# A change to a kernel

A Trainium2 kernel in raw Bass. Each change is traced through the code before it is run; then its result is given, and at the end why.

## The inputs

From the reference program:

~~~python
kernel_name = 'mk_sandwich_d1_jaxref_r8_2fe901'
~~~

The reference program's inputs, by name, type and shape:

~~~text
L0_attn_x: float32 [1, 2048, 128]
L0_attn_Wq: float32 [128, 128]
L0_attn_Wk: float32 [128, 128]
L0_attn_Wv: float32 [128, 128]
L0_attn_gq: float32 [8]
L0_attn_gk: float32 [8]
L0_attn_Wo: float32 [128, 128]
L0_attn_bo: float32 [128]
L0_attn_ln_w: float32 [128]
L0_attn_ln_b: float32 [128]
L0_ffn_ln_gamma: float32 [128]
L0_ffn_ln_beta: float32 [128]
L0_ffn_router_w: float32 [128, 8]
L0_ffn_gate_up_w: float32 [8, 128, 1024]
L0_ffn_down_w: float32 [8, 512, 128]
L0_ffn_shared_gate_up_w: float32 [128, 256]
L0_ffn_shared_down_w: float32 [128, 128]
~~~

## The kernel

This version passes the check below. Parts that the changes do not touch are left out, as marked.

~~~python
from contextlib import ExitStack
import concourse.bass as bass
from concourse import mybir
P = 128
T = 2048
D = 128
H = 16
HD = D // H
SLOTS = 4
G = 4
NG = H // G
TB = 512
SUB = TB // P
NB = T // TB
ST = T // P
E = 8
F = 512
FC = F // P
NQKV = 3 * D + H
NT = 15
NU = NT + 1
WE = 2 * F + FC * D
GS, DS = 3, 5
ROUNDS = NG * ST
LAG = 3
THRESH, SHARP, EPS, NORM_EPS = 0.29514, 15.0, 1e-5, 1e-12
QK_SCALE = 64.0
RSQRT_MAGIC = 1597463007.0
F32 = mybir.dt.float32
F32R = mybir.dt.float32r
F16 = mybir.dt.float16
BF16 = mybir.dt.bfloat16
I32 = mybir.dt.int32
U32 = mybir.dt.uint32
ALU = mybir.AluOpType
ACT = mybir.ActivationFunctionType
AX_X = mybir.AxisListType.X
LOW_SLOT, HIGH_AGAIN, LOW_AGAIN = (1, 2), (2, 1), (3, 3)
C_ID, C_MA, C_MB, C_IO = 0, P, 2 * P, 3 * P
C_FULL, C_UPTO, C_TILE = C_IO + E, C_IO + E + SUB, C_IO + E + SUB + E * E
V_LNW, V_LNB, V_GAM, V_BET, V_GQ, V_GK, V_BO = 0, 1, 2, 3, 4, 5, 5 + HD
V_GROW, V_BROW = V_BO + D, V_BO + 2 * D
NCONST, NVEC = C_TILE + NT, 5 + HD + 3 * D
K_IDENT, K_UNDER, K_ONES = 0, P, 2 * P
S_X, S_W, S_D, S_HI, S_LO, S_SIG, S_PROD, S_OUT, S_GAM, S_BET, S_RX = range(11)
X_TOP, HID_BITS = 14, 22
OUT_ROUND, TURN_ROUND, ROUTE_ROUND, RANK_ROUND, SHARED_ROUND = 1, 8, 9, 11, 14
SUM_ROUND, FINISH_ROUND = 17, 19
FIRST_UNIT, LAST_UNIT = 22, 57
PROJECT_ROUND = LAST_UNIT + LAG + 1
GATE_ROUNDS = (ST - 1, 2 * ST - 1, 3 * ST - 1, LAST_UNIT + LAG)
MAX_ROUND, BOUND_ROUND, SCALE_ROUND, SPLIT_ROUND = 17, 26, 29, 33
PROLOGUE = [("tokens", 0), ("project", 0), ("square", 0), ("tokens", 1), ("project", 1), ("high", 0),
# ... lines 54 to 56 left out
WIDE_FROM = 9
def score_pair(n):
    return (n - 2 * WIDE_FROM) % 3 if n >= 2 * WIDE_FROM else n % 2
def scores_before(n):
    return max([m + 1 for m in range(max(n - 40, 0), n) if score_pair(m) == score_pair(n)], default=0)
def unit_round(u, part):
    if u == 0:
        return (SHARED_ROUND, FIRST_UNIT - 1, SHARED_ROUND + 1)[part]
    return FIRST_UNIT + (3 * (u - 1) + part) * (LAST_UNIT + 1 - FIRST_UNIT) // (3 * NT)
def build(nc, x, wqkv, vecs, consts, ident16, wo, router, gu, down, out):
    ctx = ExitStack()
    with ctx:
        def sb(name, shape, dt=F32):
            return ctx.enter_context(nc.sbuf_tensor(name, shape, dt))
        def sem(name):
            return ctx.enter_context(nc.semaphore(name))
        const_sb = sb("const_sb", [P, NCONST])
        vec_sb = sb("vec_sb", [P, NVEC])
        id16 = sb("id16", [P, 3 * P], F16)
        wo_sb = sb("wo_sb", [P, NG, D])
        rw_sb = sb("rw_sb", [P, E])
        hid_hi = sb("hid_hi", [P, LAG, TB], F16)
        hid_lo = sb("hid_lo", [P, LAG, TB], F16)
        vg = sb("vg", [P, ST, H, HD])
        qT = sb("qT", [P, NG, TB], F16)
        coll = sb("coll", [P, NG, TB])
        gate_q = sb("gate_q", [P, TB])
# ... lines 84 to 89 left out
        tok = sb("tok", [P, SUB, D])
        xn_hi = sb("xn_hi", [P, TB], F16)
        xn_lo = sb("xn_lo", [P, TB], F16)
        xrow = sb("xrow", [P, SUB, 2 * D], F16)
        xT = sb("xT", [P, 3, 2 * P], F16)
        gu_ring = sb("gu_ring", [P, GS, 4 * F], F16)
        dn_ring = sb("dn_ring", [P, DS, 2 * FC * D], F16)
        gu_shared = sb("gu_shared", [P, 4 * P], F16)
        dn_shared = sb("dn_shared", [P, 2 * D], F16)
        y_tok = sb("y_tok", [P, 2, SUB, D])
        wmax = sb("wmax", [P, 2, E + 1])
# ... lines 101 to 120 left out
        hot = sb("hot", [P, 2, SUB, E])
        mask = sb("mask", [P, SUB, E], F16)
        full = sb("full", [P, E, SUB])
        tiles = sb("tiles", [P, E])
# ... lines 125 to 132 left out
        tilef = sb("tilef", [P, NT])
        tile_e = sb("tile_e", [P, NT], I32)
        work = sb("work", [P, E * WE + 3 * P])
        gate_c = [work[:, n * TB:(n + 1) * TB] for n in (0, 1)]
        prod = [work[:, n * TB:(n + 1) * TB] for n in (2, 3)]
        sg = [work[:, n * TB:(n + 1) * TB] for n in (4, 5)]
        hid = [work[:, n * TB:(n + 1) * TB] for n in (6, 7)]
        x1 = [work[:, n * TB:(n + 1) * TB].rearrange("p (s d) -> p s d", s=SUB) for n in (8, 9)]
        acc, result, xa = [work[:, n * TB:(n + 1) * TB].rearrange("p (s d) -> p s d", s=SUB) for n in (10, 11, 12)]
        xnT = work[:, 13 * TB:14 * TB]
        y_out = work[:, 14 * TB:14 * TB + NT * D].rearrange("p (n d) -> p n d", d=D)
        xg = work[:, 18 * TB:18 * TB + NT * D].bitcast(F16).rearrange("p (n d) -> p n d", d=2 * D)
        def gu_in(e):
            return work[:, e * WE:e * WE + (2 * F if e < E else 2 * P)]
        def down_in(e):
            return work[:, e * WE + 2 * F:(e + 1) * WE] if e < E else work[:, e * WE + 2 * P:e * WE + 3 * P]
        kT = sb("kT", [P, NG, T], F16)
        res = sb("res", [P, 2, G, TB])
        NQK = 2 * SUB * H
        with ExitStack() as pro_ctx:
            def scratch(name, shape, dt=F32):
                return pro_ctx.enter_context(nc.sbuf_tensor(name, shape, dt))
            x_sb = scratch("x_sb", [P, ST, D])
            w_qkv = scratch("w_qkv", [P, NQKV])
            w_scaled = scratch("w_scaled", [P, 2 * D + H])
            lnb_all = scratch("lnb_all", [P, P])
            ssq = scratch("ssq", [P, NQK])
            rn = scratch("rn", [P, NQK])
            rn_t = scratch("rn_t", [P, NQK])
            gk_prod = scratch("gk_prod", [P, H, HD])
            gk_s = scratch("gk_s", [P, SUB * H])
            pwork = scratch("pwork", [P, 12 * TB])
        hT = pwork[:, 0:TB]
        raw = [m.rearrange("p (s n) -> p s n", s=SUB)
               for m in (pwork[:, TB:TB + SUB * NQKV], coll[:].rearrange("p g t -> p (g t)")[:, 0:SUB * NQKV])]
        heads = [m[:, :, 0:2 * D].rearrange("p s (n d) -> p s n d", d=HD) for m in raw]
        q_out = y_tok[:].rearrange("p n s d -> p (n s d)").bitcast(F16).rearrange("p (g t) -> p g t", g=NG)
        sq = pwork[:, 6 * TB:8 * TB].rearrange("p (n d) -> p n d", d=HD)
        split = pwork[:, 8 * TB:12 * TB].bitcast(F16).rearrange(
            "p (w n s d) -> p w n s d", w=2, s=SLOTS, d=HD)
        q_dram = nc.dram_tensor("q_dram", (NB, P, NG, TB), F16).ap()
        gu_dram = nc.dram_tensor("gu_dram", (E, P, 4 * F), F16).ap()
        dn_dram = nc.dram_tensor("dn_dram", (E, P, 2 * FC * D), F16).ap()
        bound_dram = nc.dram_tensor("bound_dram", (P * 3,), F32).ap()
        xs_dram = nc.dram_tensor("xs_dram", (NT * P, 2 * D), F16).ap()
        ys_dram = nc.dram_tensor("ys_dram", (NT * P, D), F32).ap()
        S = ctx.enter_context(nc.psum_tensor("S", [P, G, TB], F32))
        AV = ctx.enter_context(nc.psum_tensor("AV", [P, TB], F32))
        GB = ctx.enter_context(nc.psum_tensor("GB", [P, TB], F32))
        UO = ctx.enter_context(nc.psum_tensor("UO", [P, 2, TB], F32))
        UB, OB = UO[:, 0, :], UO[:, 1, :]
        ident = const_sb[:, C_ID:C_ID + P]
        iota = const_sb[:, C_IO:C_IO + E]
        def col(n):
            return vec_sb[:, n:n + 1]
# ... lines 188 to 196 left out
        bound_ready = sem("bound_ready")
        bound_saved = sem("bound_saved")
        in_bounds = sem("in_bounds")
        scales = sem("scales")
        scaled = sem("scaled")
        weights_split = sem("weights_split")
        weights_saved = [sem(f"weights_saved{n}") for n in range(GS)]
        mask_ready = sem("mask_ready")
        rank_mm = sem("rank_mm")
        slot_ready = sem("slot_ready")
        tile_ready = sem("tile_ready")
        row_ready = sem("row_ready")
        scattered = sem("scattered")
        tiles_in = [sem(f"tiles_in{n}") for n in range(3)]
        tile_mm = sem("tile_mm")
        tile_turned = sem("tile_turned")
        gu_loaded = [sem(f"gu_loaded{n}") for n in range(GS)]
        dn_loaded = [sem(f"dn_loaded{n}") for n in range(DS)]
        y_ready = sem("y_ready")
        y_saved = sem("y_saved")
        y_gathered = sem("y_gathered")
        setup = sem("setup")
        pro = sem("pro")
        h_ready = sem("h_ready")
        hT_mm = sem("hT_mm")
        hT_ready = sem("hT_ready")
        qkv_mm = sem("qkv_mm")
        raw_ready = sem("raw_ready")
        sq_ready = sem("sq_ready")
        unit_ready = sem("unit_ready")
        hi_ready = sem("hi_ready")
        lo_ready = sem("lo_ready")
        repeated = sem("repeated")
        vg_ready = sem("vg_ready")
        qk_tr = sem("qk_tr")
        qk_copied = sem("qk_copied")
        q_saved = sem("q_saved")
# ... lines 234 to 236 left out
        sig_done = sem("sig_done")
        av_mm = sem("av_mm")
        gateb_mm = sem("gateb_mm")
        gateb_copied = sem("gateb_copied")
# ... lines 241 to 247 left out
        twt_ready = sem("twt_ready")
        gate_mm = sem("gate_mm")
        up_mm = sem("up_mm")
        gate_clipped = sem("gate_clipped")
        prod_ready = sem("prod_ready")
        sg_ready = sem("sg_ready")
        hid_ready = sem("hid_ready")
        hid_high = sem("hid_high")
        hid_split = sem("hid_split")
        down_mm = sem("down_mm")
        out_ready = sem("out_ready")
        out_saved = sem("out_saved")
        def late(i):
            return i == NB
        def gate_bank(i, u):
            return S[:, 0, :] if late(i) and u % 2 else GB[:]
        def up_bank(i, u):
            return (S[:, 1, :] if u % 2 else UB) if late(i) else GB[:]
        def shared_bank(i):
            return UB if late(i) else GB[:]
        def y_bank(i, u):
            return ((OB if u % 2 else AV[:]) if late(i) else GB[:])[:, 0:D]
        def tile_bank(i, t):
            return S[:, 2 + t % 2, :].bitcast(F16)[:, 0:2 * P] if late(i) else GB[:].bitcast(F16)[:, (2 + t % 2) * 2 * P:(3 + t % 2) * 2 * P]
        def turned_with(u):
            return (0, 1) if u == 0 else tuple(range(u + 1, min(u + 2, NT)))
        def turned_until(u):
            return min(u + 2, NT)
        def tile_group(t):
            return 0 if t < 2 else 1 if t < 8 else 2
        def scale(n):
            return scl[:, n:n + 1]
        def score_banks(i, k, half):
            pair = score_pair(2 * (i * ROUNDS + k) + half)
            return UO[:] if pair == 2 else S[:, 2 * pair:2 * pair + 2, :]
        def turned_bank(b, n):
            dst = (q_out if b else qT[:]) if n < 2 else kT[:, :, b * TB:(b + 1) * TB]
            return dst[:, 2 * (n % 2):2 * (n % 2) + 2, :], (UB, OB)[n % 2].bitcast(F16).rearrange("p (g t) -> p g t", g=2)
        def rsqrt(link, v, y, t):
            link(nc.vector.tensor_scalar(t.bitcast(I32), v.bitcast(I32), 1, None, ALU.logical_shift_right))
            link(nc.vector.tensor_scalar(y.bitcast(I32), t.bitcast(I32), -1.0, RSQRT_MAGIC, ALU.mult, ALU.add))
            link(nc.vector.tensor_tensor(t, y, y, ALU.mult))
            link(nc.vector.tensor_tensor(t, t, v, ALU.mult))
            link(nc.vector.scalar_tensor_tensor(out=t, in0=t, scalar=-10.0 / 3, in1=t, op0=ALU.add, op1=ALU.mult))
            link(nc.vector.scalar_tensor_tensor(out=y, in0=t, scalar=5.0, in1=y, op0=ALU.add, op1=ALU.mult))
            link(nc.vector.scalar_tensor_tensor(out=t, in0=y, scalar=-0.5 * 0.375 ** 3, in1=y, op0=ALU.mult, op1=ALU.mult))
            link(nc.vector.tensor_tensor(t, t, v, ALU.mult))
            link(nc.vector.scalar_tensor_tensor(out=y, in0=t, scalar=1.5 * 0.375, in1=y, op0=ALU.add, op1=ALU.mult))
        class Steps:
            def __init__(self, eng, s, base):
                self.eng, self.s, self.base, self.n = eng, s, base, 0
            def count(self, ins):
                self.n += 1
                ins.then_inc(self.s, 1)
            def after(self, n):
                self.eng.wait_ge(self.s, self.base + n)
            def __call__(self, ins, alone=False):
                self.count(ins)
                self.eng.wait_ge(self.s, self.base + self.n)
                if alone:
                    self.eng.memset(pause[:], 0.0)
        def wait(eng, s, value):
            if not isinstance(value, int) or value > 0:
                eng.wait_ge(s, value)
        block = ctx.enter_context(nc.Block())
        @block.sync
        def _(sp):
# ... lines 315 to 319 left out
            for e in range(E + 1):
                sp.dma_start(gu_in(e), gu[:, e * 2 * F:e * 2 * F + (2 * F if e < E else 2 * P)]).then_inc(in_weights[e // 3], 16)
                sp.dma_start(down_in(e), down[:, e * FC * D:(e + 1) * FC * D if e < E else e * FC * D + D]).then_inc(in_weights[e // 3], 16)
            sp.wait_ge(cleared, 1)
            sp.dma_start(xs_dram.rearrange("(n p) d -> p n d", p=P),
                         gu_ring[:].rearrange("p n d -> p (n d)")[:, 0:NT * 2 * D].rearrange("p (n d) -> p n d", d=2 * D)).then_inc(xs_cleared, 16)
            for b in range(NB):
                sp.wait_ge(qk_copied, 4 * b + 2)
                sp.dma_start(q_dram[b], q_out if b else qT[:]).then_inc(q_saved, 16)
            def stage(i, g):
                sp.wait_ge(gateb_mm, i * NG + g + 1)
                sp.wait_ge(score_mm, 2 * (i * ROUNDS + (g + 1) * ST))
                sp.dma_start(qT[:, g, :], q_dram[i + 1, :, g, :]).then_inc(q_staged[g], 16)
            def residual(i):
                wait(sp, out_ready, i - 2)
                sp.dma_start(x1[i % 2], x[:, (i - 1) * SUB:i * SUB, :]).then_inc(in_x1, 16)
            def save_weights(e):
                sp.wait_ge(weights_split, e + 1)
                sp.dma_start(gu_dram[e], gu_ring[:, e % GS, :]).then_inc(weights_saved[e % GS], 16)
                sp.dma_start(dn_dram[e], dn_ring[:, e % GS, :]).then_inc(weights_saved[e % GS], 16)
            def load_weights(i, t):
                m = (i - 1) * NT + t
                e = sp.value_load(tile_e[0:1, t:t + 1], min_val=0, max_val=E - 1)
                if m >= GS:
                    n = m - GS
                    sp.wait_ge(up_mm, n // NT * NU + n % NT + 2)
                sp.dma_start(gu_ring[:, m % GS, :], gu_dram[bass.ds(e, 1)].rearrange("o p n -> p (o n)")).then_inc(gu_loaded[m % GS], 16)
                if m >= DS:
                    n = m - DS
                    sp.wait_ge(down_mm, n // NT * NU + n % NT + 2)
                sp.dma_start(dn_ring[:, m % DS, :], dn_dram[bass.ds(e, 1)].rearrange("o p n -> p (o n)")).then_inc(dn_loaded[m % DS], 16)
            def load_tiles(i, n):
                t0, t1 = ((0, 2), (2, 8), (8, NT))[n]
                if n == 0:
                    sp.wait_ge(scattered, i * 2 * SUB * 16)
                    wait(sp, tile_mm, (i - 1) * NT)
                sp.dma_start(xg[:, t0:t1, :], xs_dram[t0 * P:t1 * P, :].rearrange("(n p) d -> p n d", p=P)).then_inc(tiles_in[n], 16)
            def save_y(i, t):
                if t == 0:
                    wait(sp, y_gathered, (i - 1) * 2 * SUB * 16)
                sp.wait_ge(y_ready, (i - 1) * NU + t + 2)
                sp.dma_start(ys_dram[t * P:(t + 1) * P, :], y_out[:, t, :]).then_inc(y_saved, 16)
            def save_result(i):
                sp.wait_ge(out_ready, i)
                sp.dma_start(out[:, (i - 1) * SUB:i * SUB, :], result).then_inc(out_saved, 16)
            def experts(i, attention):
                staged = 0
                sp.wait_ge(tile_ready, i)
                load_weights(i, 0)
# ... lines 369 to 374 left out
                for t in range(2, NT):
                    while attention and (staged + 1) * ST < unit_round(t - 1, 0):
                        stage(i, staged)
                        staged += 1
# ... lines 379 to 397 left out
            stage(0, 3)
            for n in range(GS):
                sp.wait_ge(weights_saved[n], len(range(n, E, GS)) * 32)
            for i in range(1, NB + 1):
                experts(i, i < NB - 1)
# ... lines 403 to 409 left out
        def _(pool):
            nc.gpsimd.memset(gu_ring[:].rearrange("p n d -> p (n d)")[:, 0:NT * 2 * D], 0.0).then_inc(cleared, 1)
            for b in range(NB):
                for done, src, dst in ((hi_ready, (0, 0), HIGH_AGAIN), (lo_ready, LOW_SLOT, LOW_AGAIN)):
# ... lines 414 to 417 left out
            def scatter(i):
                pool.wait_ge(slot_ready, i)
                pool.wait_ge(row_ready, i * 2)
                if i == 1:
                    pool.wait_ge(xs_cleared, 16)
                for n in range(3):
                    wait(pool, tiles_in[n], (i - 1) * 16)
                for n in (0, 1):
                    for j in range(SUB):
                        nc.gpsimd.indirect_dma_start(
                            xs_dram, bass.IndirectOffsetOnAxis(ap=slot[:, i % 2, n * SUB + j:n * SUB + j + 1], axis=0),
                            xrow[:, j, :], None).then_inc(scattered, 16)
            def gather(i):
                pool.wait_ge(y_saved, i * NT * 16)
                if i == 1:
                    pool.wait_ge(q_saved, NB * 16)
                wait(pool, out_ready, i - 1)
                for n in (0, 1):
                    for j in range(SUB):
                        nc.gpsimd.indirect_dma_start(
                            y_tok[:, n, j, :], None, ys_dram,
                            bass.IndirectOffsetOnAxis(ap=slot[:, i % 2, n * SUB + j:n * SUB + j + 1], axis=0)).then_inc(y_gathered, 16)
            for i in range(1, NB + 1):
                if i > 1:
# ... lines 442 to 452 left out
        def _(act):
# ... lines 454 to 457 left out
            def transposed(b):
                act.wait_ge(hT_mm, b + 1)
                wait(act, qkv_mm, b * SUB)
                nc.scalar.activation(hT, UB, ACT.Copy).then_inc(hT_ready, 1)
            def project(b):
                if b >= 2:
                    act.wait_ge(lo_ready, 2 * b - 2)
                for j in range(SUB):
                    act.wait_ge(qkv_mm, b * SUB + j + 1)
                    nc.scalar.activation(raw[b % 2][:, j, :], (GB, OB)[j % 2][:, 0:NQKV], ACT.Copy).then_inc(raw_ready, 1)
            def square(b):
                act.wait_ge(raw_ready, b * SUB + SUB)
                nc.scalar.activation(sq.rearrange("p (s n) d -> p s n d", s=SUB), heads[b % 2], ACT.Square).then_inc(sq_ready, 1)
            def high_parts(b):
                act.wait_ge(unit_ready, b + 1)
                for w in (0, 1):
                    nc.scalar.activation(split[:, w, :, 0, :].rearrange("p (s h) d -> p s h d", s=SUB),
                                         heads[b % 2][:, :, w * H:(w + 1) * H, :], ACT.Copy).then_inc(hi_ready, 1)
            def turn(b):
                for n in range(4):
                    if n == 0 and b >= 2:
                        act.wait_ge(q_saved, b * 16)
                    act.wait_ge(qk_tr, b * 4 + n + 1)
                    nc.scalar.activation(*turned_bank(b, n), ACT.Copy).then_inc(qk_copied, 1)
            def silu(i, c):
                n = (i - 1) * NU + c
                act.wait_ge(gate_clipped, n + 1)
                if c >= 2:
                    act.wait_ge(hid_ready, n - 1)
                nc.scalar.activation(sg[c % 2], gate_c[c % 2], ACT.Sigmoid, scale=scale(S_SIG)).then_inc(sg_ready, 1)
            def tile_copied(i, t):
                act.wait_ge(tile_mm, (i - 1) * NT + t + 1)
                if t >= 3:
                    act.wait_ge(up_mm, (i - 1) * NU + t - 1)
                nc.scalar.activation(xT[:, t % 3, :], tile_bank(i, t), ACT.Copy).then_inc(tile_turned, 1)
            def hidden_high(i, c):
                n = (i - 1) * NU + c
                act.wait_ge(hid_ready, n + 1)
                if c >= LAG:
                    act.wait_ge(down_mm, n - LAG + 1)
                nc.scalar.activation(hid_hi[:, c % LAG], hid[c % 2], ACT.Copy).then_inc(hid_high, 1)
            def top_weights(i):
                act.wait_ge(diff_ready, i)
                nc.scalar.activation(twt[:, i % 2, 0, :], tdiff[:], ACT.Sigmoid, scale=-1.0).then_inc(twt_ready, 1)
                nc.scalar.activation(twt[:, i % 2, 1, :], tdiff[:], ACT.Sigmoid).then_inc(twt_ready, 1)
            def sigmoids(i, k):
                for half in (0, 1):
                    act.wait_ge(score_mm, i * 2 * ROUNDS + 2 * k + half + 1)
                    nc.scalar.activation(
                        res[:, k % 2, 2 * half:2 * half + 2, :].rearrange("p h t -> p (h t)"),
                        score_banks(i, k, half).rearrange("p h t -> p (h t)"), ACT.Sigmoid,
                        bias=-SHARP * THRESH, scale=SHARP / (QK_SCALE * QK_SCALE)).then_inc(sig_done, 1)
            def rounds(i, experts, first=0):
                for k in range(first, ROUNDS):
                    sigmoids(i, k)
                    if experts:
                        if k == ROUTE_ROUND:
                            top_weights(i)
                        for u in range(NU):
                            if unit_round(u, 0) == k:
                                silu(i, u)
# ... lines 519 to 540 left out
        def _(pe):
            pe.wait_ge(in_qkv, 16)
            pe.wait_ge(in_const, 3 * 16)
            def turn_hidden(b, turned):
                pe.wait_ge(h_ready, b * SUB + SUB)
                wait(pe, qk_copied, 4 * turned)
                wait(pe, hT_ready, b)
                for j in range(SUB):
                    mm = nc.tensor.transpose(UB[:, j * P:(j + 1) * P], tok[:, j, :], ident)
                mm.then_inc(hT_mm, 1)
            def project_qkv(b, turned):
                pe.wait_ge(hT_ready, b + 1)
                if b == 0:
                    pe.wait_ge(setup, 4)
                wait(pe, qk_copied, 4 * turned)
                for j in range(SUB):
                    wait(pe, raw_ready, max(b * SUB + j - 1, 0))
                    bank, h, n = (GB, OB)[j % 2], hT[:, j * P:(j + 1) * P], 2 * D + H
                    nc.tensor.matmul(bank[:, 0:n], lnb_all[:], w_qkv[:, 0:n], start=True, stop=False)
                    nc.tensor.matmul(bank[:, 0:n], h, w_scaled[:], start=False, stop=True)
                    nc.tensor.matmul(bank[:, n:NQKV], h, w_qkv[:, n:NQKV], start=True, stop=True).then_inc(qkv_mm, 1)
            def turn_qk(b, projected, tokens):
                pe.wait_ge(raw_ready, projected * SUB)
                pe.wait_ge(hT_ready, tokens)
                pe.wait_ge(hi_ready, b * 2 + 2)
                for n in range(4):
                    pe.wait_ge(lo_ready, b * 2 + n // 2 + 1)
                    pe.wait_ge(repeated, b * 4 + n // 2 + 3)
                    if n >= 2:
                        pe.wait_ge(qk_copied, b * 4 + n - 1)
                    bank = (UB, OB)[n % 2][:].bitcast(F16)
                    for gg in (0, 1):
                        for j in range(SUB):
                            first = j * H + (2 * (n % 2) + gg) * G
                            mm = nc.tensor.transpose(
                                bank[:, gg * TB + j * P:gg * TB + (j + 1) * P],
                                split[:, n // 2, first:first + G, :, :].rearrange("p n s d -> p (n s d)"), id16[:, K_IDENT:K_IDENT + P])
                    mm.then_inc(qk_tr, 1)
            def scores(i, k):
# ... lines 580 to 584 left out
                for j in range(G):
                    if j % 2 == 0:
                        wait(pe, sig_done, scores_before(2 * (i * ROUNDS + k) + j // 2))
                        if (i, k, j) == (0, WIDE_FROM, 0):
                            pe.wait_ge(qk_copied, 4 * NB)
                        banks = score_banks(i, k, j // 2)
                    r = slice(32 * j, 32 * j + 32)
                    mm = nc.tensor.matmul(banks[:, j % 2, :], kT[r, g, s * P:(s + 1) * P], qT[r, g, :], start=True, stop=True)
                    if j % 2 == 1:
                        mm.then_inc(score_mm, 1)
            def values(i, k):
                g, s = k // ST, k % ST
                if s == 0:
                    wait(pe, coll_ready, i * NG + g)
                if i == 0:
                    pe.wait_ge(vg_ready, s // SUB + 1)
                for j in range(G):
                    if j % 2 == 0:
                        pe.wait_ge(sig_done, i * 2 * ROUNDS + 2 * k + j // 2 + 1)
                    mm = nc.tensor.matmul(AV[32 * j:32 * j + HD, :], vg[:, s, G * g + j, :], res[:, k % 2, j, :],
                                          start=s == 0, stop=s == ST - 1)
                mm.then_inc(av_mm, 1)
            def free(readers):
                for s, value in readers:
                    wait(pe, s, value)
            def gate_rows(i, g, readers):
                free(readers)
                if i == 0 and g == 0:
                    pe.wait_ge(setup, 7)
                nc.tensor.matmul(GB[:], gm_a[:], qT[:, g, :], start=True, stop=False)
                nc.tensor.matmul(GB[:], gm_b[:], qT[:, g, :], start=False, stop=True).then_inc(gateb_mm, 1)
            def project_first(i, g, readers):
                if g == 0:
                    free(readers)
                    if i == 0:
                        pe.wait_ge(in_w, 2 * 16)
                pe.wait_ge(coll_ready, i * NG + g + 1)
                for j in range(SUB):
                    nc.tensor.matmul(GB[:, j * D:(j + 1) * D], coll[:, g, j * P:(j + 1) * P], wo_sb[:, g, :],
                                     start=g == 0 and j == 0, stop=False)
            def project_last(i):
                pe.wait_ge(coll_ready, i * NG)
                for j in range(SUB):
                    mm = nc.tensor.matmul(GB[:, j * D:(j + 1) * D], coll[:, NG - 1, j * P:(j + 1) * P], wo_sb[:, NG - 1, :],
                                          start=False, stop=j == SUB - 1)
                mm.then_inc(proj_mm, 1)
            def turn_tokens(i):
                pe.wait_ge(n2_ready, i)
                for j in range(SUB):
                    mm = nc.tensor.transpose(GB[:, j * P:(j + 1) * P], tok[:, j, :], ident)
                mm.then_inc(n2_mm, 1)
            def route(i):
                pe.wait_ge(xn_ready, i * 3 - 2)
                for j in range(SUB):
                    mm = nc.tensor.matmul(GB[:, j * E:(j + 1) * E], xnT[:, j * P:(j + 1) * P], rws[:], start=True, stop=True)
                mm.then_inc(router_mm, 1)
            def rank(i):
                pe.wait_ge(mask_ready, i)
                under, ones = id16[:, K_UNDER:K_UNDER + P], id16[:, K_ONES:K_ONES + P]
                for j in range(SUB):
                    for m in range(j + 1):
                        nc.tensor.matmul(GB[:, j * E:(j + 1) * E], under if m == j else ones, mask[:, m, :], start=m == 0, stop=m == j)
                for m in range(SUB):
                    mm = nc.tensor.matmul(GB[:, SUB * E:(SUB + 1) * E], ones, mask[:, m, :], start=m == 0, stop=m == SUB - 1)
                mm.then_inc(rank_mm, 1)
            def turn_tile(i, t):
                pe.wait_ge(tiles_in[tile_group(t)], i * 16)
                if t >= 2 and late(i):
                    pe.wait_ge(tile_turned, (i - 1) * NT + t - 1)
                for w in (0, 1):
                    mm = nc.tensor.transpose(tile_bank(i, t)[:, w * P:(w + 1) * P], xg[:, t, w * P:(w + 1) * P], id16[:, K_IDENT:K_IDENT + P])
                mm.then_inc(tile_mm, 1)
            def three_passes(bank, w_hi, w_lo, v_hi, v_lo, first=True, last=True):
                for n, (w, v) in enumerate(((w_hi, v_hi), (w_hi, v_lo), (w_lo, v_hi))):
                    mm = nc.tensor.matmul(bank, w, v, start=first and n == 0, stop=last and n == 2)
                return mm
            def expand(bank, u, m, w):
                if u == 0:
                    g = gu_shared[:].rearrange("p (h w n) -> p h w n", h=2, w=2)
                    return three_passes(bank, g[:, 0, w, :], g[:, 1, w, :], xn_hi[:], xn_lo[:])
                g = gu_ring[:, m % GS, :].rearrange("p (h w n) -> p h w n", h=2, w=2)
                v = xT[:, (u - 1) % 3, :]
                for c in range(FC):
                    f = slice(c * P, (c + 1) * P)
                    mm = three_passes(bank[:, f], g[:, 0, w, f], g[:, 1, w, f], v[:, 0:P], v[:, P:2 * P])
                return mm
            def gate(i, u, readers):
                n, m = (i - 1) * NU + u, (i - 1) * NT + u - 1
                free(readers)
                if u == 0:
                    pe.wait_ge(xn_ready, i * 3)
                    pe.wait_ge(weights_split, E + 1)
                else:
                    pe.wait_ge(tile_turned, m + 1)
                    pe.wait_ge(gu_loaded[m % GS], (m // GS + 1) * 16)
                expand(gate_bank(i, u), u, m, 0).then_inc(gate_mm, 1)
                return [(gate_clipped, n + 1)]
            def up(i, u, readers):
                n, m = (i - 1) * NU + u, (i - 1) * NT + u - 1
                free(readers)
                expand(up_bank(i, u), u, m, 1).then_inc(up_mm, 1)
                return [(prod_ready, n + 1)]
            def shared_out(i, readers):
                n = (i - 1) * NU
                free(readers)
                pe.wait_ge(hid_split, n + 1)
                for j in range(SUB):
                    t = slice(j * P, (j + 1) * P)
                    mm = three_passes(shared_bank(i)[:, j * D:(j + 1) * D], hid_hi[:, 0, t], hid_lo[:, 0, t],
                                      dn_shared[:, 0:D], dn_shared[:, D:2 * D])
                mm.then_inc(down_mm, 1)
                return [(y_ready, n + 1)]
            def hidden_out(i, u, readers):
                n, m = (i - 1) * NU + u, (i - 1) * NT + u - 1
                free(readers)
                pe.wait_ge(hid_split, n + 1)
                pe.wait_ge(dn_loaded[m % DS], (m // DS + 1) * 16)
                w = dn_ring[:, m % DS, :].rearrange("p (h c d) -> p h c d", h=2, c=FC)
                for c in range(FC):
                    t = slice(c * P, (c + 1) * P)
                    mm = three_passes(y_bank(i, u), hid_hi[:, u % LAG, t], hid_lo[:, u % LAG, t], w[:, 0, c, :], w[:, 1, c, :],
                                      c == 0, c == FC - 1)
                mm.then_inc(down_mm, 1)
                return [(y_ready, n + 1)]
            def turn_tiles(i, u, readers):
                free(readers)
                for t in turned_with(u):
                    turn_tile(i, t)
                return [(tile_turned, (i - 1) * NT + turned_until(u))]
            def unit_part(i, u, part, readers):
                if part == 0:
                    return gate(i, u, readers)
                if part == 2:
                    return up(i, u, readers)
                read = []
                if u > LAG:
                    read += hidden_out(i, u - LAG, readers)
                if turned_with(u):
                    read += turn_tiles(i, u, [] if u > LAG else readers)
                return read
            def rounds(i, experts, first=0):
                readers = [(gateb_copied, i * NG)] if experts else [(qk_copied, 4 * NB)]
                for k in range(first, ROUNDS):
                    parts = [(u, part) for u in range(NU) for part in (0, 1, 2) if experts and unit_round(u, part) == k]
                    scores(i, k)
                    if experts:
# ... lines 731 to 747 left out
                    elif i > 0:
                        values(i - 1, ROUNDS - 1)
                    if (LAG, 1) in parts[:1]:
                        readers = shared_out(i, readers)
# ... lines 752 to 759 left out
            def late_out(i, u):
                n = (i - 1) * NU + u
                if u == 0:
                    shared_out(i, [(prod_ready, n + LAG)])
                else:
                    hidden_out(i, u, [(y_ready, n - 1)] if u >= 3 else [])
# ... lines 766 to 783 left out
            for i in range(1, NB):
                rounds(i, True)
            values(NB - 1, ROUNDS - 1)
            project_last(NB)
            turn_tokens(NB)
# ... lines 789 to 803 left out
        def _(dve):
# ... lines 805 to 809 left out
            def stats(link, src, first=0, count=SUB):
                for j in range(count):
                    ins = v.bn_stats(bst[:, j, :], src(j))
                    if j < count - 1:
                        link.count(ins)
                    else:
                        link(ins, alone=True)
                aggregate(link, first, count)
            def aggregate(link, first=0, count=SUB):
                for j in range(count):
                    ins = v.bn_aggr(mv[:, first + j, :], bst[:, j, :])
                    if j < count - 1:
                        link.count(ins)
                    else:
                        link(ins)
            def variance(link, out, j0, j1, second):
                e = (1.0 + EPS, EPS * EPS) if second else (1.0, EPS)
                link(v.tensor_scalar(out, mv[:, j0:j1, 1], *e, ALU.mult, ALU.add))
            link = Steps(dve, pro, 0)
            def norms(j0, j1):
                stats(link, lambda j: x_sb[:, j0 + j, :], j0, j1 - j0)
                for n in (0, 1):
                    variance(link, var12[:, n, j0:j1], j0, j1, n)
                rsqrt(link, var12[:, :, j0:j1], fac12[:, :, j0:j1], fac_t[:, :, j0:j1])
                if j0 == 0:
                    dve.wait_ge(in_const, 3 * 16)
                    v.tensor_copy(lnb_all[:], col(V_LNB).to_broadcast([P, P])).then_inc(setup, 1)
                link(v.tensor_tensor(fac2[:, j0:j1], fac12[:, 1, j0:j1], var12[:, 1, j0:j1], ALU.mult))
                link(v.tensor_tensor(fac2[:, j0:j1], fac2[:, j0:j1], fac12[:, 0, j0:j1], ALU.mult))
            def tokens(b):
                wait(dve, hT_mm, b)
                for j in range(b * SUB, (b + 1) * SUB):
                    v.tensor_scalar(tok[:, j % SUB, :], x_sb[:, j, :], mv[:, j, 0:1], fac12[:, 1, j:j + 1],
                                    ALU.subtract, ALU.mult).then_inc(h_ready, 1)
            def set_up():
                dve.wait_ge(in_qkv, 16)
                gk = vec_sb[:, V_GK:V_GK + HD].unsqueeze(1).to_broadcast([P, H, HD])
                link(v.tensor_tensor(gk_prod[:], w_qkv[:, D:2 * D].rearrange("p (h d) -> p h d", d=HD), gk, ALU.mult))
                link(v.tensor_reduce(w_qkv[:, 2 * D:2 * D + H], gk_prod[:], AX_X, ALU.add))
                v.tensor_scalar(w_scaled[:], w_qkv[:, 0:2 * D + H], col(V_LNW), None, ALU.mult).then_inc(setup, 1)
            def gate_weights():
                v.tensor_copy(gq16[:, 0:1], col(V_GQ)).then_inc(setup, 1)
                dve.wait_ge(setup, 5)
                link(v.tensor_tensor(gq_parts[:, 0:1], col(V_GQ), gq16[:, 0:1], ALU.subtract))
                link(v.tensor_copy(gq16[:, 1:2], gq_parts[:, 0:1]))
                link(v.tensor_tensor(gq_parts[:, 1:2], gq_parts[:, 0:1], gq16[:, 1:2], ALU.subtract))
                link(v.tensor_copy(gq16[:, 2:3], gq_parts[:, 1:2]))
                link(v.tensor_copy(gq_parts[:, 2:5], gq16[:, 0:3]))
                link(v.tensor_scalar(gm_t[:], const_sb[:, C_MA:C_MA + P], gq_parts[:, 2:3], None, ALU.mult))
                v.scalar_tensor_tensor(out=gm_a[:], in0=const_sb[:, C_MB:C_MB + P], scalar=gq_parts[:, 3:4], in1=gm_t[:],
                                       op0=ALU.mult, op1=ALU.add).then_inc(setup, 1)
                v.tensor_scalar(gm_b[:], const_sb[:, C_MA:C_MA + P], gq_parts[:, 4:5], None, ALU.mult).then_inc(setup, 1)
# ... lines 862 to 875 left out
            def gated_values(b):
                v.tensor_tensor(vg[:, b * SUB:(b + 1) * SUB, :, :],
                                raw[b % 2][:, :, 2 * D + H:NQKV].rearrange("p s (h d) -> p s h d", d=HD),
                                gk_s[:].rearrange("p (s h) -> p s h", s=SUB).unsqueeze(3).to_broadcast([P, SUB, H, HD]),
                                ALU.mult).then_inc(vg_ready, 1)
            def low_parts(b):
                for w in (0, 1):
                    dve.wait_ge(hi_ready, b * 2 + w + 1)
                    hi, lo = (split[:, w, :, n, :].rearrange("p (s h) d -> p s h d", s=SUB) for n in (0, LOW_SLOT[w]))
                    v.tensor_tensor(lo, heads[b % 2][:, :, w * H:(w + 1) * H, :], hi, ALU.subtract).then_inc(lo_ready, 1)
# ... lines 886 to 901 left out
            def collapse(i, g):
                dve.wait_ge(av_mm, i * ROUNDS + (g + 1) * ST)
                dve.wait_ge(gateb_copied, i * NG + g + 1)
                if g == 0:
                    wait(dve, proj_mm, i)
                v.tensor_tensor(coll[:, g, :], AV[:], gate_q[:], ALU.mult).then_inc(coll_ready, 1)
# ... lines 908 to 939 left out
            def expert_in(i):
                dve.wait_ge(n2_mm, i)
                v.tensor_scalar(xnT, GB[:], scale(S_GAM), scale(S_BET), ALU.mult, ALU.add).then_inc(xn_ready, 1)
            def shared_in(i):
                dve.wait_ge(xn_ready, i * 3 - 2)
                v.tensor_copy(xn_hi[:], xnT).then_inc(xn_ready, 1)
                dve.wait_ge(xn_ready, i * 3 - 1)
                v.tensor_tensor(xn_lo[:], xnT, xn_hi[:], ALU.subtract).then_inc(xn_ready, 1)
            def rows_scaled(i, link):
                rows = [grow[:, n, :].unsqueeze(1).to_broadcast([P, SUB, D]) for n in (0, 1)]
                link(v.tensor_tensor(xa, tok[:], rows[0], ALU.mult))
                link(v.tensor_tensor(xa, xa, rows[1], ALU.add))
            def rows_split(i):
                wait(dve, scattered, (i - 1) * 2 * SUB * 16)
                v.tensor_copy(xrow[:, :, 0:D], xa).then_inc(row_ready, 1)
                dve.wait_ge(row_ready, i * 2 - 1)
                v.tensor_tensor(xrow[:, :, D:2 * D], xa, xrow[:, :, 0:D], ALU.subtract).then_inc(row_ready, 1)
# ... lines 957 to 996 left out
            def hidden(i, u, part):
                n = (i - 1) * NU + u
                if part == 0:
                    dve.wait_ge(gate_mm, n + 1)
                    if u >= 2:
                        dve.wait_ge(sg_ready, n - 1)
                    v.tensor_scalar(gate_c[u % 2], gate_bank(i, u), scale(S_HI), scale(S_LO), ALU.min, ALU.max).then_inc(gate_clipped, 1)
                else:
                    dve.wait_ge(up_mm, n + 1)
                    dve.wait_ge(gate_clipped, n + 1)
                    if u >= 2:
# ... lines 1008 to 1010 left out
            def hidden_low(i, u):
                n = (i - 1) * NU + u
                if not late(i):
                    dve.wait_ge(hid_ready, n + 1)
                    if u >= LAG:
                        dve.wait_ge(down_mm, n - LAG + 1)
                    v.tensor_copy(hid_hi[:, u % LAG], hid[u % 2]).then_inc(hid_high, 1)
                dve.wait_ge(hid_high, n + 1)
                v.tensor_tensor(hid_lo[:, u % LAG], hid[u % 2], hid_hi[:, u % LAG], ALU.subtract).then_inc(hid_split, 1)
            def tile_copied(i, t):
                dve.wait_ge(tile_mm, (i - 1) * NT + max(t + 1, 2))
                if t >= 3:
                    dve.wait_ge(up_mm, (i - 1) * NU + t - 1)
                v.tensor_copy(xT[:, t % 3, :], tile_bank(i, t)).then_inc(tile_turned, 1)
            def outputs(i, u):
                dve.wait_ge(down_mm, (i - 1) * NU + u + 1)
                if u == 0:
                    v.tensor_scalar(acc, shared_bank(i).rearrange("p (s d) -> p s d", s=SUB), scale(S_OUT), None, ALU.mult).then_inc(y_ready, 1)
                    return
                if u == 1:
                    wait(dve, y_saved, (i - 1) * NT * 16)
                v.tensor_scalar(y_out[:, u - 1, :], y_bank(i, u), scale(S_OUT), None, ALU.mult).then_inc(y_ready, 1)
            def drain(i, n):
                if late(i) and n < 2:
                    hidden_low(i, NU - 2 + n)
                outputs(i, NU - LAG + n)
                if not late(i) and n < 2:
                    hidden_low(i, NU - 2 + n)
# ... lines 1039 to 1053 left out
            def weight_max(e):
                if e % 3 == 0:
                    dve.wait_ge(in_weights[e // 3], 3 * 32)
                for n, src in enumerate((gu_in(e), down_in(e))):
                    link.count(v.tensor_reduce(wmax[:, n, e:e + 1], src, AX_X, ALU.max, apply_absolute_value=True))
            def bound_all():
                link.after(link.n)
                link.count(v.tensor_reduce(bound[:, 1:3], wmax[:], AX_X, ALU.max))
                link(v.tensor_reduce(bound[:, 0:1], vec_sb[:, V_GAM:V_BET + 1], AX_X, ALU.add, apply_absolute_value=True))
                v.tensor_scalar(bound[:, 0:1], bound[:, 0:1], 11.32, None, ALU.mult).then_inc(bound_ready, 1)
# ... lines 1064 to 1070 left out
                def col_of(n):
                    return scl[:, n:n + 1]
# ... lines 1073 to 1086 left out
            def split_weights(e):
                if e < E:
# ... lines 1089 to 1091 left out
                    if e >= GS:
                        dve.wait_ge(weights_saved[e % GS], e // GS * 32)
                else:
                    gu_to, dn_to = gu_shared[:], dn_shared[:]
# ... lines 1096 to 1109 left out
            def sum_up(i, link):
                dve.wait_ge(y_gathered, i * 2 * SUB * 16)
                for n in (0, 1):
                    for j in range(SUB):
                        link.count(v.scalar_tensor_tensor(out=acc[:, j, :], in0=y_tok[:, n, j, :], scalar=twt[:, i % 2, n, j:j + 1],
                                                          in1=acc[:, j, :], op0=ALU.mult, op1=ALU.add))
                    link.after(link.n)
                stats(link, lambda j: acc[:, j, :])
            def finish(i, link):
                variance(link, s_var, 0, SUB, False)
                rsqrt(link, s_var, s_fac, s_t)
                for j in range(SUB):
                    link.count(v.tensor_scalar(acc[:, j, :], acc[:, j, :], mv[:, j, 0:1], s_fac[:, j:j + 1],
                                               ALU.subtract, ALU.mult))
                link.after(link.n)
                dve.wait_ge(out_saved, i * 16)
                v.tensor_tensor(result, acc, x1[i % 2], ALU.add).then_inc(out_ready, 1)
            def gates(i, g):
                dve.wait_ge(gateb_mm, i * NG + g + 1)
                wait(dve, coll_ready, i * NG + g)
                v.tensor_scalar(gate_q[:], GB[:], 1.0 / QK_SCALE, None, ALU.mult).then_inc(gateb_copied, 1)
# ... lines 1131 to 1189 left out
def _layout(inputs):
# ... lines 1191 to 1201 left out
    gq = np.tile(a["attn_gq"], P // HD)[:, None]
# ... lines 1203 to 1218 left out
def kernel(**inputs):
# ... lines 1220 to 1225 left out
    for name, a in _layout(inputs).items():
        a = _np.ascontiguousarray(a)
        arrays[f"in_{name}"] = a
        args.append(nc.dram_tensor(f"in_{name}", a.shape, _mybir.dt.from_np(a.dtype), kind="ExternalInput").ap())
    args.append(nc.dram_tensor("out_0", (P, ST, D), _mybir.dt.float32, kind="ExternalOutput").ap())
# ... lines 1231 to 1235 left out
~~~

## The check

Each version is built for the chip and then run in the instruction-level simulator with its race detector on. The run must end, and the outputs must be finite and agree with the reference within bounds. A version can fail by a data race, a semaphore race, a deadlock, NaN or inf, wrong values, a read of memory that it has not written, or a refusal by the build. The simulator fills memory that was never written with NaN and refuses most reads of bytes that still belong to an earlier tile. The race detector takes semaphore waits and drains, with what follows from them, as order. Queue order serves between TensorE's matmuls and transposes, except in the row-tile case below; on another engine it does not order a compute instruction's write after an earlier compute instruction's read, whatever the distance. It also counts as data races, when nothing orders them, two engines on one PSUM bank and 32-partition quadrant, reads included; two matmuls from different row tiles of one tiling mode into one bank and quadrant; and two Pool instructions in which different Q7 cores both read or both write the same 16 partitions, the cores being counted from each operand's start partition. A wait on an engine's compute instruction covers its earlier compute instructions. Most reads of SBUF or PSUM bytes last written under another tensor's name are refused, padding included.

## Change 1, to the kernel above

~~~diff
--- before.py
+++ after.py
@@ -148,6 +148,9 @@
             return work[:, e * WE + 2 * F:(e + 1) * WE] if e < E else work[:, e * WE + 2 * P:e * WE + 3 * P]
         kT = sb("kT", [P, NG, T], F16)
         res = sb("res", [P, 2, G, TB])
+        kT_rows, res_rows, vg_rows = kT[:].rearrange("p g t -> p (g t)"), res[:].rearrange("p n g t -> p (n g t)").bitcast(F16), vg[:].rearrange("p s h d -> p (s h d)").bitcast(F16)
+        gu_more = [kT_rows[:, n * 4 * F:(n + 1) * 4 * F] for n in range(4)] + [res_rows[:, n * 4 * F:(n + 1) * 4 * F] for n in (2, 3)]
+        dn_more = [vg_rows[:, n * 2 * FC * D:(n + 1) * 2 * FC * D] for n in range(4)]
         NQK = 2 * SUB * H
         with ExitStack() as pro_ctx:
             def scratch(name, shape, dt=F32):
@@ -212,6 +215,8 @@
         tile_turned = sem("tile_turned")
         gu_loaded = [sem(f"gu_loaded{n}") for n in range(GS)]
         dn_loaded = [sem(f"dn_loaded{n}") for n in range(DS)]
+        gu_extra = [sem(f"gu_extra{n}") for n in range(len(gu_more))]
+        dn_extra = [sem(f"dn_extra{n}") for n in range(len(dn_more))]
         y_ready = sem("y_ready")
         y_saved = sem("y_saved")
         y_gathered = sem("y_gathered")
@@ -269,6 +274,20 @@
             return ((OB if u % 2 else AV[:]) if late(i) else GB[:])[:, 0:D]
         def tile_bank(i, t):
             return S[:, 2 + t % 2, :].bitcast(F16)[:, 0:2 * P] if late(i) else GB[:].bitcast(F16)[:, (2 + t % 2) * 2 * P:(3 + t % 2) * 2 * P]
+        def gu_place(i, t):
+            m, n = (i - 1) * NT + t, t - GS
+            if late(i) and n >= 0:
+                if n < len(gu_more):
+                    return gu_more[n], gu_extra[n], 16
+                m = (i - 1) * NT + t - len(gu_more)
+            return gu_ring[:, m % GS, :], gu_loaded[m % GS], (m // GS + 1) * 16
+        def dn_place(i, t):
+            m, n = (i - 1) * NT + t, t - DS
+            if late(i) and n >= 0:
+                if n < len(dn_more):
+                    return dn_more[n], dn_extra[n], 16
+                m = (i - 1) * NT + t - len(dn_more)
+            return dn_ring[:, m % DS, :], dn_loaded[m % DS], (m // DS + 1) * 16
         def turned_with(u):
             return (0, 1) if u == 0 else tuple(range(u + 1, min(u + 2, NT)))
         def turned_until(u):
@@ -340,14 +359,19 @@
             def load_weights(i, t):
                 m = (i - 1) * NT + t
                 e = sp.value_load(tile_e[0:1, t:t + 1], min_val=0, max_val=E - 1)
-                if m >= GS:
-                    n = m - GS
+                if late(i) and t == GS:
+                    sp.wait_ge(av_mm, NB * ROUNDS)
+                more_gu, more_dn = (len(gu_more), len(dn_more)) if late(i) else (0, 0)
+                to, loaded, _ = gu_place(i, t)
+                if m >= GS and not (more_gu and GS <= t < GS + more_gu):
+                    n = m - GS - (more_gu if GS <= t - more_gu < 2 * GS else 0)
                     sp.wait_ge(up_mm, n // NT * NU + n % NT + 2)
-                sp.dma_start(gu_ring[:, m % GS, :], gu_dram[bass.ds(e, 1)].rearrange("o p n -> p (o n)")).then_inc(gu_loaded[m % GS], 16)
-                if m >= DS:
-                    n = m - DS
+                sp.dma_start(to, gu_dram[bass.ds(e, 1)].rearrange("o p n -> p (o n)")).then_inc(loaded, 16)
+                to, loaded, _ = dn_place(i, t)
+                if m >= DS and not (more_dn and DS <= t < DS + more_dn):
+                    n = m - DS - (more_dn if DS <= t - more_dn < 2 * DS else 0)
                     sp.wait_ge(down_mm, n // NT * NU + n % NT + 2)
-                sp.dma_start(dn_ring[:, m % DS, :], dn_dram[bass.ds(e, 1)].rearrange("o p n -> p (o n)")).then_inc(dn_loaded[m % DS], 16)
+                sp.dma_start(to, dn_dram[bass.ds(e, 1)].rearrange("o p n -> p (o n)")).then_inc(loaded, 16)
             def load_tiles(i, n):
                 t0, t1 = ((0, 2), (2, 8), (8, NT))[n]
                 if n == 0:
@@ -658,11 +682,11 @@
                 for n, (w, v) in enumerate(((w_hi, v_hi), (w_hi, v_lo), (w_lo, v_hi))):
                     mm = nc.tensor.matmul(bank, w, v, start=first and n == 0, stop=last and n == 2)
                 return mm
-            def expand(bank, u, m, w):
+            def expand(bank, u, i, w):
                 if u == 0:
                     g = gu_shared[:].rearrange("p (h w n) -> p h w n", h=2, w=2)
                     return three_passes(bank, g[:, 0, w, :], g[:, 1, w, :], xn_hi[:], xn_lo[:])
-                g = gu_ring[:, m % GS, :].rearrange("p (h w n) -> p h w n", h=2, w=2)
+                g = gu_place(i, u - 1)[0].rearrange("p (h w n) -> p h w n", h=2, w=2)
                 v = xT[:, (u - 1) % 3, :]
                 for c in range(FC):
                     f = slice(c * P, (c + 1) * P)
@@ -676,13 +700,13 @@
                     pe.wait_ge(weights_split, E + 1)
                 else:
                     pe.wait_ge(tile_turned, m + 1)
-                    pe.wait_ge(gu_loaded[m % GS], (m // GS + 1) * 16)
-                expand(gate_bank(i, u), u, m, 0).then_inc(gate_mm, 1)
+                    pe.wait_ge(*gu_place(i, u - 1)[1:])
+                expand(gate_bank(i, u), u, i, 0).then_inc(gate_mm, 1)
                 return [(gate_clipped, n + 1)]
             def up(i, u, readers):
                 n, m = (i - 1) * NU + u, (i - 1) * NT + u - 1
                 free(readers)
-                expand(up_bank(i, u), u, m, 1).then_inc(up_mm, 1)
+                expand(up_bank(i, u), u, i, 1).then_inc(up_mm, 1)
                 return [(prod_ready, n + 1)]
             def shared_out(i, readers):
                 n = (i - 1) * NU
@@ -698,8 +722,8 @@
                 n, m = (i - 1) * NU + u, (i - 1) * NT + u - 1
                 free(readers)
                 pe.wait_ge(hid_split, n + 1)
-                pe.wait_ge(dn_loaded[m % DS], (m // DS + 1) * 16)
-                w = dn_ring[:, m % DS, :].rearrange("p (h c d) -> p h c d", h=2, c=FC)
+                pe.wait_ge(*dn_place(i, u - 1)[1:])
+                w = dn_place(i, u - 1)[0].rearrange("p (h c d) -> p h c d", h=2, c=FC)
                 for c in range(FC):
                     t = slice(c * P, (c + 1) * P)
                     mm = three_passes(y_bank(i, u), hid_hi[:, u % LAG, t], hid_lo[:, u % LAG, t], w[:, 0, c, :], w[:, 1, c, :],
~~~

### Trace

1. Hunks in diff order.
 - Views: `gu_more` is four 2048-element f16 slices of `kT` plus slices 2 and 3 of `res` as f16. `dn_more` is four 1024-element f16 slices of `vg`.
 - Semaphores: six `gu_extra` and four `dn_extra`.
 - `gu_place(i, t)` and `dn_place(i, t)`: each gives a buffer, a semaphore and a wait value.
 - `load_weights` on SP: a new wait on `av_mm`, skipped ring waits, shifted ring waits, and new destinations.
 - `expand`: parameter `m` becomes `i`; weights come from `gu_place`.
 - `gate` and `up`: wait and call sites follow.
 - `hidden_out`: wait and weight view come from `dn_place`.

2. View sizes. `kT` is [P, 4, 2048] f16, 8192 elements, so four slices of 4F = 2048 fill it exactly. `res` is [P, 2, 4, 512] fp32, 4096 words or 8192 f16; slices 2 and 3 cover f16 4096 to 8191, which is all of `res[:, 1]`. `vg` is 16·16·8 = 2048 fp32, 4096 f16, four slices of 2·4·128 = 1024. All are in bounds. They are views of the same tensors, so writer and reader share a name: the DMA writes each slice whole through it and PE reads through it. The sources `gu_dram[e]` and `dn_dram[e]` are f16 with 2048 and 1024 columns, so there is no cast on the SP queue. The matmul operands stay f16 [128, 128] slices starting at partition 0, which is legal. SBUF does not grow.

3. Is late `i` only 4? `late(i)` is `i == NB` with NB = 4. For i = 1..3 `gu_place` gives m = (i-1)·15+t, ring slot m % 3 and (m//3+1)·16, as before; PE calls it with t = u-1, which is the old m. `more_gu` and `more_dn` are 0, so the old waits remain. Nothing changes there.

4. gu ring at i = 4. m = 45+t. t = 0, 1, 2 go to slots 0, 1, 2 with target (15+1)·16 = 256; each slot had 15 loads from m = 0..44, so this is the 16th. t = 3..8 use extras 0..5, target 16. For t = 9 the renumbered m is 54-6 = 48: slot 0, target 272, the 17th load. t = 12 gives 51: slot 0, 288, the 18th. t = 14 gives 53: slot 2, 288. The counts are continuous.

5. gu reuse waits. t = 0: n = 42, `up_mm` ≥ 2·16+12+2 = 46, tile 12 of i = 3, the last user of slot 0. t = 3..8: no ring wait. t = 9: t-6 = 3 lies in 3..5, so n = 54-3-6 = 45 and `up_mm` ≥ 48+0+2 = 50. Unit 1 has index 48+1 = 49, so its up increment makes 50; tile 0 held slot 0. t = 11: n = 47, target 52, tile 2 in slot 2. t = 12: t-6 = 6 lies outside, so n = 54, target 48+9+2 = 59, tile 9, the occupant of slot 0. t = 14: n = 56, tile 11 in slot 2. Each wait names the right occupant.

6. dn ring. t = 0..4: slots 0..4, target (9+1)·16 = 160, the 10th load. t = 5..8: extras 0..3. t = 9: 54-4 = 50, slot 0, 176. t = 13: 54, slot 4, 176. t = 14: 55, slot 0, 192. Waits: t = 9 has t-4 = 5, so n = 45 and `down_mm` ≥ 50, tile 0. t = 13 has t-4 = 9 < 10, so n = 58-9 = 49, target 54, tile 4 in slot 4. t = 14 has t-4 = 10, outside, so n = 54, target 59, tile 9, which was put in slot 0. This closes.

7. Can two loads in flight meet one wait on a shared semaphore? The Trainium skill's DMA page warns that two DMAs in flight on one semaphore may pass a wait early. For slot 0, t = 9 is issued only after `up_mm` 50; PE reached that increment after passing `gu_loaded[0]` ≥ 256. t = 12 follows tile 9's up, which passed 272. For dn, t = 9 follows `down_mm` 50, after `dn_loaded[0]` ≥ 160; t = 14 follows 59, after 176. Each extra semaphore takes one DMA. No partial count can leak.

8. Does the overwrite of `kT`, `res` and `vg` come after every old access? The guard is `if late(i) and t == GS: sp.wait_ge(av_mm, NB * ROUNDS)`, target 256. `values` increments `av_mm` once per (i, k), 4·64 = 256 times, the last being `values(NB - 1, ROUNDS - 1)`. That instruction is after every `scores` on PE, so a wait on it covers all reads of `kT`, `vg` and `res`; the check counts a wait on an engine's compute instruction as covering that engine's earlier compute instructions, and the TensorE page says matmuls complete in program order.

9. The old writers also matter. ACT writes `res` in `sigmoids`; PE waits `sig_done` up to the last half before the last values. ACT writes `kT` in `turn`, and DVE the last block's columns of it; PE waits `qk_copied` ≥ 4·NB. DVE writes `vg` in `gated_values`; PE waits `vg_ready` up to 4 in i = 0. These orders pass through PE to SP by the `av_mm` wait. Attention runs only for i = 0..3, as `for i in range(1, NB): rounds(i, True)` shows on PE, so no printed line rewrites these buffers in the tail. Extra dn loads, t = 5..8, come later on the same SP stream, behind the same wait, provided t = 3 is issued first; the loop `for t in range(2, NT)` runs upward, though its call lines are left out.

10. Could the `av_mm` wait hang SP? `experts(4)` begins with `sp.wait_ge(tile_ready, i)`. Routing for block 4 depends on `project_last(NB)`, which PE issues after the final `values`. The target is therefore already met when SP reaches t = 3. The other waits became weaker: tile 0 where t = 9 formerly needed tile 6 (gu) or tile 4 (dn); t = 12..14 on gu keep their old targets, as does t = 14 on dn. No new cycle appears.

11. PE read side. For late u = 4, `gate` waits `gu_extra[0]` ≥ 16 and both `expand` calls read `gu_more[0]`; u = 10 waits `gu_loaded[0]` ≥ 272. `up` carries no load wait but follows the same unit's gate, and so its wait, in PE's program. `hidden_out` for u = 6 waits `dn_extra[0]` ≥ 16 and reads `dn_more[0]`. Wait and view come from one function, so they agree. The printed `expand` callers are both converted; the tail lines and `unit` are left out.

12. Ten semaphores are added; the limit is 256 per NeuronCore by the skill's overview. The printed declarations number far fewer, though the total is not fully visible. PSUM banks, xT pacing and tile waits are untouched.

13. Weighing: counts, occupants and buffer sizes all agree. The riskiest access is the SP DMA into `res[:, 1]`, `kT` and `vg` while attention might still read them; `sp.wait_ge(av_mm, NB * ROUNDS)` closes it. The remaining doubt is in left-out call lines. The forecast is a pass.

Verdict before the run: it passes the check (chance of passing: 88 in 100).

### Result

The version passed the check.

## Why change 1 passed

A near version failed with a data race:

~~~text
RaceCondition: Single-core race (core 0)
WRITE(gu_ring) without proper synchronization with prior op READ(gu_ring) which is PE instruction #4518, but this WRITE is only synchronized with PE instructions through #4502. The current op is SDMA packets on HWDGE queue of SP (qSPDynamicHW) engines 0,1,2,3,4,5,6,7,8,9,10,11,12,13,14,15 (#242 on engine 0).
Prior Instruction I-9803 :  PE Matmult out=[dt.float32@GB_set:[[512, 128], [1, 128]]] in=[dt.float16@xT_set+128:[[768, 128], [1, 128]], dt.float16@gu_ring_set:[[6144, 128], [1, 128]]] start_tensor_calc=False stop_tensor_calc=False tile_size=(128, 128) tile_position=(0, 0) 
[cut]
~~~

From that version to this one:

~~~diff
--- before.py
+++ after.py
@@ -365,10 +365,10 @@
                 to, loaded, _ = gu_place(i, t)
                 if m >= GS and not (more_gu and GS <= t < GS + more_gu):
-                    n = m - GS - (more_gu if t >= GS else 0)
+                    n = m - GS - (more_gu if GS <= t - more_gu < 2 * GS else 0)
                     sp.wait_ge(up_mm, n // NT * NU + n % NT + 2)
                 sp.dma_start(to, gu_dram[bass.ds(e, 1)].rearrange("o p n -> p (o n)")).then_inc(loaded, 16)
                 to, loaded, _ = dn_place(i, t)
                 if m >= DS and not (more_dn and DS <= t < DS + more_dn):
-                    n = m - DS - (more_dn if t >= DS else 0)
+                    n = m - DS - (more_dn if DS <= t - more_dn < 2 * DS else 0)
                     sp.wait_ge(down_mm, n // NT * NU + n % NT + 2)
                 sp.dma_start(to, dn_dram[bass.ds(e, 1)].rearrange("o p n -> p (o n)")).then_inc(loaded, 16)
~~~

The easiest place to break was reuse of the rings after the extra places in block 4. With `gu_place`, t = 3..8 go elsewhere and t = 9..11 come back to slots 0..2, last held by tiles 0..2. From t = 12 the occupants are tiles 9..11, so the shift by `more_gu` must stop there. The line `n = m - GS - (more_gu if GS <= t - more_gu < 2 * GS else 0)` does that: at t = 12, n = 54 and `up_mm` must reach 59, which follows tile 9's up.

The near version subtracted 6 for every `t >= GS`: n = 48 and target 53, tile 3's unit. SP could then refill slot 0 while tile 9 was still being read. The message fits: `gu_ring` at offset 0, `xT_set+128` (xT slot 0) and `GB`, which is the late gate bank of an even unit, here u = 10. The write is ordered only through PE #4502, while the read is #4518. The pair is likely t = 12's load against unit 10's gate; the message does not name the tiles. On dn, the near line gave t = 14 the target 55 instead of 59; that race is not run separately.

The rule comes from the message: a DMA write must be ordered after the earlier PE read.

On a chip. No chip run of this version is shown, and a pass in the simulator leaves that open.

The trace in hindsight. The forecast was right. Step 5 decided it, with step 6 for dn: both separate tiles that return to a slot vacated by block 4's first loads (gu t = 9..11) from those that follow another returning tile (t = 12..14). The recounts agree: gu targets 46, 50, 52 and 59; dn targets 50, 54 and 59; load targets 256, 272 and 288 for gu, 160, 176 and 192 for dn. Step 8's guard, 4·64 = 256, also holds. Steps 9, 10 and 11 rest in part on left-out lines: the tail, the call order in `experts`, and the routing chain behind `tile_ready`. The pass settles those doubts for the simulator's checks only.

To carry over. When extra buffers are inserted into a ring for one block, recompute for each later load which tile last held its slot, through the second lap too, and check that the wait names that tile.
